# Output-weight row rebuilt from the split float32r weights in a transpose bank, and an uneven tile split for the second sequence's top-k pick

A Trainium2 kernel in raw Bass, reviewed for correctness before it was run.

## The reference

~~~python
import numpy as np
import jax
import jax.numpy as jnp
def _softmax(x, axis=-1):
    return jax.nn.softmax(x, axis=axis)
def _gelu(x):
    return jax.nn.gelu(x, approximate=True)
def _silu(x):
    return jax.nn.silu(x)
def _sigmoid(x):
    return jax.nn.sigmoid(x)
def _layernorm(x, axis=-1, eps=1e-05):
    m = jnp.mean(x, axis=axis, keepdims=True)
    v = jnp.var(x, axis=axis, keepdims=True)
    return (x - m) / jnp.sqrt(v + eps)
def _scatter_add(tgt, idx, src, axis=0):
    return tgt.at[idx].add(src)
def _segment_sum(src, seg, n):
    return jax.ops.segment_sum(src, seg, n)
kernel_name = 'mk_seq_preln_d1_jaxref_r4_f49497'
def setup_inputs(seed: int=0):
    np.random.seed(seed)
    _w = jnp.asarray
    def _L0_attn_setup():
        import jax, jax.numpy as jnp
        import numpy as np
        D_MODEL = 512
        GN_EPS = 1e-05
        key = jax.random.key(seed)
        ks = jax.random.split(key, 6)
        B, T, D = (4, 512, D_MODEL)
        s = 1.0 / np.sqrt(D)
        return {'x': jax.random.normal(ks[0], (B, T, D), dtype=jnp.float32), 'Wr': jax.random.normal(ks[1], (D, D), dtype=jnp.float32) * s, 'Wk': jax.random.normal(ks[2], (D, D), dtype=jnp.float32) * s, 'Wv': jax.random.normal(ks[3], (D, D), dtype=jnp.float32) * s, 'Wo': jax.random.normal(ks[4], (D, D), dtype=jnp.float32) * s, 'decay': jnp.ones((D,), dtype=jnp.float32) * 0.99, 'gn_weight': jnp.ones((D,), dtype=jnp.float32), 'gn_bias': jnp.zeros((D,), dtype=jnp.float32)}
    _L0_attn_in = _L0_attn_setup()
    def _L0_ffn_setup():
        import jax, jax.numpy as jnp
        import numpy as np
        E = 64
        K = 4
        H = 512
        I = 384
        C = 64
        B, S = (1, 512)
        key = jax.random.key(seed)
        ks = jax.random.split(key, 8)
        sh = 1.0 / np.sqrt(H).astype(np.float32)
        si = 1.0 / np.sqrt(I).astype(np.float32)
        return {'x': jax.random.normal(ks[0], (B, S, H), jnp.float32), 'w_router': jax.random.normal(ks[1], (E, H), jnp.float32) * sh, 'w_gate': jax.random.normal(ks[2], (E, H, I), jnp.float32) * sh, 'w_up': jax.random.normal(ks[3], (E, H, I), jnp.float32) * sh, 'w_down': jax.random.normal(ks[4], (E, I, H), jnp.float32) * si, 'w_sh_gate': jax.random.normal(ks[5], (H, I), jnp.float32) * sh, 'w_sh_up': jax.random.normal(ks[6], (H, I), jnp.float32) * sh, 'w_sh_down': jax.random.normal(ks[7], (I, H), jnp.float32) * si}
    _L0_ffn_in = _L0_ffn_setup()
    _d = {'L0_attn_x': _L0_attn_in['x'], 'L0_attn_Wr': _L0_attn_in['Wr'], 'L0_attn_Wk': _L0_attn_in['Wk'], 'L0_attn_Wv': _L0_attn_in['Wv'], 'L0_attn_Wo': _L0_attn_in['Wo'], 'L0_attn_decay': _L0_attn_in['decay'], 'L0_attn_gn_weight': _L0_attn_in['gn_weight'], 'L0_attn_gn_bias': _L0_attn_in['gn_bias'], 'L0_ffn_w_router': _L0_ffn_in['w_router'], 'L0_ffn_w_gate': _L0_ffn_in['w_gate'], 'L0_ffn_w_up': _L0_ffn_in['w_up'], 'L0_ffn_w_down': _L0_ffn_in['w_down'], 'L0_ffn_w_sh_gate': _L0_ffn_in['w_sh_gate'], 'L0_ffn_w_sh_up': _L0_ffn_in['w_sh_up'], 'L0_ffn_w_sh_down': _L0_ffn_in['w_sh_down']}
    _x0 = _d['L0_attn_x']
    _d['L0_attn_x'] = jax.random.normal(jax.random.fold_in(jax.random.key(seed), 1), (2, 1024, 512), dtype=_x0.dtype)
    del _x0
    return _d
def reference(L0_attn_x, L0_attn_Wr, L0_attn_Wk, L0_attn_Wv, L0_attn_Wo, L0_attn_decay, L0_attn_gn_weight, L0_attn_gn_bias, L0_ffn_w_router, L0_ffn_w_gate, L0_ffn_w_up, L0_ffn_w_down, L0_ffn_w_sh_gate, L0_ffn_w_sh_up, L0_ffn_w_sh_down):
    def _L0_attn_ref(x, Wr, Wk, Wv, Wo, decay, gn_weight, gn_bias):
        import jax, jax.numpy as jnp
        import numpy as np
        D_MODEL = 512
        GN_EPS = 1e-05
        B, T, D = x.shape
        r = jax.nn.sigmoid(jnp.einsum('btd,ed->bte', x, Wr))
        k = jnp.einsum('btd,ed->bte', x, Wk)
        v = jnp.einsum('btd,ed->bte', x, Wv)
        d = jax.nn.sigmoid(decay)
        log_decay = jnp.log(jnp.clip(d, 1e-07, None))
        pos = jnp.arange(T, dtype=x.dtype)
        scale = jnp.exp(pos[:, None] * log_decay[None, :])
        scaled = k * v / jnp.clip(scale, 1e-10, None)[None]
        state = jnp.cumsum(scaled, axis=1) * scale[None]
        out = r * state
        mean = jnp.mean(out, axis=(1, 2), keepdims=True)
        var = jnp.mean(jnp.square(out - mean), axis=(1, 2), keepdims=True)
        normed = (out - mean) * jax.lax.rsqrt(var + GN_EPS)
        normed = normed * gn_weight + gn_bias
        return jnp.einsum('btd,ed->bte', normed, Wo)
    def _L0_ffn_ref(x, w_router, w_gate, w_up, w_down, w_sh_gate, w_sh_up, w_sh_down):
        import jax, jax.numpy as jnp
        import numpy as np
        E = 64
        K = 4
        H = 512
        I = 384
        C = 64
        B, S = (1, 512)
        b, s, h = x.shape
        xf = x.reshape(-1, h)
        T = xf.shape[0]
        P = T * K
        logits = xf @ w_router.T
        top_vals, top_idx = jax.lax.top_k(logits, K)
        w_tok = jax.nn.softmax(top_vals.astype(jnp.float32), axis=-1)
        e_flat = top_idx.reshape(-1)
        tok_flat = jnp.repeat(jnp.arange(T), K)
        w_flat = w_tok.reshape(-1)
        order = jnp.argsort(e_flat)
        tok_s = tok_flat[order]
        w_s = w_flat[order]
        counts = jnp.zeros((E,), jnp.int32).at[e_flat].add(1)
        offsets = jnp.cumsum(counts) - counts
        pos = offsets[:, None] + jnp.arange(C)[None, :]
        valid = jnp.arange(C)[None, :] < counts[:, None]
        pos_c = jnp.clip(pos, 0, P - 1)
        tok_ec = tok_s[pos_c]
        w_ec = jnp.where(valid, w_s[pos_c], 0.0)
        x_ec = xf[tok_ec]
        g = jax.nn.silu(jnp.einsum('ech,ehi->eci', x_ec, w_gate))
        u = jnp.einsum('ech,ehi->eci', x_ec, w_up)
        y = jnp.einsum('eci,eih->ech', g * u, w_down)
        contrib = (y * w_ec[..., None]).reshape(-1, h)
        combined = jnp.zeros_like(xf).at[tok_ec.reshape(-1)].add(contrib)
        sg = jax.nn.silu(xf @ w_sh_gate)
        su = xf @ w_sh_up
        combined = combined + sg * su @ w_sh_down
        return combined.reshape(b, s, h)
    x = L0_attn_x
    x = x + _L0_attn_ref(_layernorm(x, axis=-1), L0_attn_Wr, L0_attn_Wk, L0_attn_Wv, L0_attn_Wo, L0_attn_decay, L0_attn_gn_weight, L0_attn_gn_bias)
    x = x + _L0_ffn_ref(_layernorm(x, axis=-1), L0_ffn_w_router, L0_ffn_w_gate, L0_ffn_w_up, L0_ffn_w_down, L0_ffn_w_sh_gate, L0_ffn_w_sh_up, L0_ffn_w_sh_down)
    return x
_drawn_inputs = setup_inputs
def setup_inputs(seed=0):
    import zlib
    import numpy as np
    out = dict(_drawn_inputs(seed))
    spreads = {'L0_attn_decay': (0.9900000095367432, 0.2),
     'L0_attn_gn_weight': (1.0, 0.2),
     'L0_attn_gn_bias': (0.0, 0.1)}
    factors = {}
    for name, (base, spread) in spreads.items():
        noise = np.random.default_rng([zlib.crc32(name.encode()), seed]).standard_normal(out[name].shape)
        drawn = base * np.exp(spread * noise) if base else spread * noise
        out[name] = jnp.asarray(drawn.astype(out[name].dtype))
    for name, factor in factors.items():
        out[name] = (out[name] * factor).astype(out[name].dtype)
    return out
~~~

## The kernel before

This version passed the check below.

Parts that the change does not touch are left out, as marked.

~~~python
from contextlib import ExitStack
import concourse.bass as bass
from concourse import mybir
F32 = mybir.dt.float32
F32R = mybir.dt.float32r
U32 = mybir.dt.uint32
I32 = mybir.dt.int32
BF16 = mybir.dt.bfloat16
ALU = mybir.AluOpType
ACT = mybir.ActivationFunctionType
AX = mybir.AxisListType
P = 128
SEQS, T, D = 2, 1024, 512
TOKENS = SEQS * T
KC = D // P
TILES = T // P
HALF = 512
STEPS = KC * T // HALF
E, TOPK, I, C = 64, 4, 384, 64
IC = I // P
ROW = D + E
LN_EPS = 1e-5
SENTINEL, TAKEN = -3.0e38, -3.3e38
NORMS = 2 * TILES + 1
MEMBER = 4096.0
GROUPS = E // 4
W = KC * I
SLOTS = 3
PIECES = 1
FILL = 2 * PIECES * 16
ADD = 16
LEAD = 4
TAIL = 3
SHARED = TOKENS // P - LEAD
LATE = TOKENS // P - LEAD
def moe_block(nc, x, wr, wk, wv, wo, decay, gn_w, gn_b, w_router, w_gate, w_up, w_down,
              sh_gate, sh_up, sh_down, out):
    xw_dram = nc.dram_tensor("xw_dram", [TOKENS, ROW], F32, kind="Internal").ap()
    xt_dram = nc.dram_tensor("xt_dram", [TOKENS // P, P, D], F32, kind="Internal").ap()
    with ExitStack() as ctx:
        def sem(name):
            return ctx.enter_context(nc.semaphore(name))
        def sem2(name):
            return [sem(f"{name}{u}") for u in range(2)]
        bank = [ctx.enter_context(nc.psum_tensor(f"bank{i}", [P, 512], F32)) for i in range(8)]
        ps_r, ps_k, ps_v, ps_t = bank[0:2], bank[2:4], bank[4:6], bank[6:8]
        ps_y, ps_l, ps_mean = [ps_r[0], ps_v[0], ps_r[1], ps_v[1]], ps_k, ps_k[1]
        ps_g, ps_u, ps_xt, ps_ht, ps_d = bank[0:2], bank[2:4], bank[4], bank[5], bank[6:8]
        ps_tok = ps_ht[:, I:I + P]
        start = (nc.sbuf_base + 63) // 64 * 64
        top = [start]
        def room(size):
            at = top[0]
            top[0] += size
            return at
        def tile(name, shape, dt=F32, at=None):
            size = 4
            for n in shape[1:]:
                size *= n
            return nc.alloc_sbuf_tensor_at(name, shape, dt, offset=room((size + 31) // 32 * 32) if at is None else at)
        K4 = 4 * T
        ident = tile("ident", [P, P])
        ident_half = tile("ident_half", [P, P], BF16)
        mean_mat = tile("mean_mat", [P, P])
        ones = tile("ones", [P, 1])
        minus_half = tile("minus_half", [P, 1])
        dec = tile("dec", [P, 5, KC])
        gnw_sb, gnb_sb = tile("gnw_sb", [P, KC]), tile("gnb_sb", [P, KC])
        ramp_at = room(HALF * 4)
        ramp = tile("ramp", [P, HALF], at=ramp_at)
        router_sb = tile("router_sb", [P, KC, E])
        wo_at = room(2 * KC * D * 4)
        wo_hi, wo_lo = (tile(f"wo_{n}", [P, KC, D], F32R, at=wo_at + i * KC * D * 4) for i, n in enumerate(("hi", "lo")))
        row_w, row_b = tile("row_w", [P, D]), tile("row_b", [P, D])
        w_at = [room(2 * 3 * W * 4) for _ in range(2)]
        assert 3 * 2 * KC * P == 2 * W
        w_parts = tile("w_parts", [P, KC, 3, 2, KC, P], F32R, at=w_at[0])
        w_hi, w_lo = ([w_parts[:, :, i, side, :, :] for i in range(3)] for side in range(2))
        ring_at = w_at[0] + 16 * K4
        RING = 4
# ... lines 81 to 83 left out
        x_at = (xhi_at, w_at[0] + 12 * K4)
        x_hi, x_lo = ([tile(f"x_{part}{h}", [P, KC, HALF], F32R, at=x_at[h] + side * 2 * K4) for h in range(2)]
                      for side, part in enumerate(("hi", "lo")))
        scale_at, inv_at, out_at = room(4 * K4), room(4 * K4), room(8 * K4)
        scale, inv = tile("scale", [P, KC, T], at=scale_at), tile("inv", [P, KC, T], at=inv_at)
        out_hi, out_lo = (tile(f"out_{n}", [P, KC, T], F32R, at=out_at + i * 4 * K4) for i, n in enumerate(("hi", "lo")))
        raw = [tile(f"{n}_raw", [P, KC, D], at=out_at + i * 2 * K4) for i, n in enumerate(("wr", "wv", "wk", "wo"))]
        rx_at, vx_at, st_at = room(K4), room(K4), room(K4)
        r_sb = [tile(f"r_sb{u}", [P, HALF], at=rx_at + u * 2048) for u in range(2)]
# ... lines 93 to 120 left out
        logits = tile("logits", [P, TILES, E + 4], at=logits_at)
        top8 = tile("top8", [P, TILES, 8])
        pick8 = tile("pick8", [P, TILES, 8])
        mask = tile("mask", [P, TILES, E], BF16, at=xn_at)
# ... lines 125 to 164 left out
        ctx.enter_context(nc.sbuf_tensor("arena", [P, (arena_end - nc.sbuf_base + 3) // 4], F32))
# ... lines 166 to 189 left out
        BATCHES = range(3, SHARED + 1, 3)
# ... lines 191 to 213 left out
        xn_turned = sem("xn_turned")
        xhi_ready, xlo_ready = sem("xhi_ready"), sem("xlo_ready")
        inv_ready = sem("inv_ready")
        r_ready, k_ready, v_ready = sem("r_ready"), sem("k_ready"), sem("v_ready")
# ... lines 218 to 232 left out
        x2_stored, xw_stored, xwT_stored = ([sem(f"{n}{i}") for i in range(4)] for n in ("x2_stored", "xw_stored", "xwT_stored"))
        mask_ready, diff_ready, wgt_ready = sem("mask_ready"), sem("diff_ready"), sem("wgt_ready")
        exp_done = sem("exp_done")
        wgt_stored = sem("wgt_stored")
# ... lines 237 to 253 left out
        def xin_place(n):
            if n < TILES and n not in (4, 5):
                i = n % 6
                return ring[i], ring_full[i], 16 * (n // 6 + 1)
            if n < TILES:
                return xin[n % 2], xin_full[n % 2], 16
            i, u = divmod(n - TILES, 3)
            return xin[u], xin_full[u], 16 * (i + 1 + (u < 2))
        def xc_place(n):
            i = n % RING if n < TILES else (n - TILES) // 2
            before = 2 if i < 2 else 1
            return x2[n], ring_full[i], 16 * (before + (n // RING if n < TILES else TILES // RING) + 1)
        def tile_part(x, n):
            h, i = divmod(n % TILES, TILES // 2)
            return x[h][:, :, i * P:(i + 1) * P]
        def split(ap, k):
            return ap[:, k, :].rearrange("p (c m) -> p c m", m=P)
        def turned_after(s):
            return {0: (4,), 1: (5, 6), 2: (7,)}.get(s, ())
        class Steps:
            def __init__(self, eng, s):
                self.eng, self.s, self.base, self.n = eng, s, 0, 0
            def then(self, ins, apart=False):
                self.n += 1
                ins.then_inc(self.s, 1)
                self.eng.wait_ge(self.s, self.base + self.n)
                if apart:
                    self.eng.nop(nofuse=True)
        block = ctx.enter_context(nc.Block())
        @block.sync
        def _(sp):
# ... lines 285 to 287 left out
            def load_matrix(p, k):
                if k < 2 and p > SLOTS:
                    sp.wait_ge((g_ready, u_ready)[k][p % 2], p // 2 - 1)
                fill_matrix(sp, p, k)
# ... lines 292 to 303 left out
            for i, w in enumerate((wr, wv, wk)):
                sp.dma_start(raw[i][:, :, :], w.rearrange("(p c) n -> p c n", c=KC)).then_inc(raw_in[i], 16)
            sp.dma_start(gnw_sb[:, :], gn_w.rearrange("(c p) -> p c", p=P), allow_slow_non_contiguous=True).then_inc(vectors_in, 16)
            sp.dma_start(gnb_sb[:, :], gn_b.rearrange("(c p) -> p c", p=P), allow_slow_non_contiguous=True).then_inc(vectors_in, 16)
            sp.dma_start(raw[3][:, :, :], wo.rearrange("(c p) n -> p c n", p=P)).then_inc(raw_in[3], 16)
            for n in range(4, 6):
                load_x(n, xin_place)
# ... lines 311 to 365 left out
            for p in range(4, 2 * GROUPS):
                if p > 4:
                    load_down(p - 2)
                if p % 2 and 2 <= (p - 3) // 2 < SHARED:
                    load_shared_tile((p - 3) // 2)
                for k in range(2):
# ... lines 372 to 375 left out
        def _(pool):
            seq = Steps(pool, pool_seq)
            pool.iota(pos_i[:, :], pattern=[[1, T]], base=0, channel_multiplier=0).then_inc(const_ready, 1)
            pool.memset(minus_half[:, :], -0.5)
            pool.memset(ident[:, :], 0.0).then_inc(ident_steps, 1)
            pool.wait_ge(ident_steps, 1)
            pool.affine_select(out=ident[:, :], in_=ident[:, :], compare_op=ALU.not_equal, fill=1.0,
                               base=0, pattern=[[-1, P]], channel_multiplier=1).then_inc(ident_steps, 1)
            norms = [0]
            def powers(count):
                for _ in range(count):
                    n = norms[0]
                    pool.wait_ge(var_ready, n + 1)
                    pool.tensor_tensor(rstd[n % 4][:, :], var_eps[n % 4][:, :], minus_half[:, :],
                                       ALU.pow).then_inc(rstd_ready, 1)
                    norms[0] += 1
            powers(1)
            pool.memset(mean_mat[:, :], 1.0 / P)
            pool.memset(ones[:, :], 1.0).then_inc(const_ready, 1)
            powers(3)
            for i in (0, 2):
                for c in range(KC):
                    if c == 0:
                        pool.wait_ge(hi_ready, i + 1)
                    ins = pool.tensor_tensor(w_lo[i][:, :, c, :], split(raw[i], c), w_hi[i][:, :, c, :].bitcast(F32), ALU.subtract)
                ins.then_inc(lo_ready, 1)
            powers(2)
            def scale_step(s):
                u, b, c = s % 2, s // STEPS, s % KC
                h = s % STEPS // KC
                t = slice(h * HALF, (h + 1) * HALF)
                pool.wait_ge(vcopy_done, s + 1)
                if b == 0:
# ... lines 409 to 412 left out
            def out_low(s):
                u, c, h = s % 2, s % KC, s % STEPS // KC
                t = slice(h * HALF, (h + 1) * HALF)
                pool.wait_ge(outhi_done, s + 1)
                pool.tensor_tensor(out_lo[:, c, t], r_sb[u][:, :], out_hi[:, c, t].bitcast(F32),
                                   ALU.subtract).then_inc(outlo_done, 1)
            def add_row(n):
                b = n // TILES
# ... lines 421 to 424 left out
            def mask_weights(b):
                pool.wait_ge(exp_done, b + 1)
                pool.wait_ge(mask_ready, 2 * (b + 1))
                pool.tensor_tensor(wgt[:, :, :], wgt[:, :, :], mask[:, :, :], ALU.mult).then_inc(masked, 1)
            def scale_weights(b):
                pool.wait_ge(sums_ready, b + 1)
                pool.tensor_tensor(wgt[:, :, :], wgt[:, :, :], wsum[:, :, :].to_broadcast([P, TILES, E]),
                                   ALU.mult).then_inc(wgt_ready, 1)
            def shift_x():
                u = norms[0] % 4
                i, turned = divmod(norms[0] - TILES - 2, 2)
                if i >= 2:
                    pool.wait_ge(*((xn_ready, TILES + i) if turned else (xw_ready, i - 1)))
# ... lines 438 to 444 left out
            for s in range(STEPS):
# ... lines 446 to 448 left out
                if s == 1:
# ... lines 450 to 453 left out
                    pool.iota(ramp[:, :], pattern=[[-1, HALF]], base=TOKENS, channel_multiplier=0,
                              allow_small_or_imprecise_dtypes=True).then_inc(const_ready, 1)
                if s:
                    out_low(s - 1)
# ... lines 458 to 532 left out
        def _(act):
            def turned_x(n):
# ... lines 535 to 538 left out
                act.activation(tile_part(x_hi, n), ps_t[bank_n][:, :].rearrange("p (c t) -> p c t", c=KC),
                               ACT.Copy).then_inc(xhi_ready, 1)
            def step(s):
                u = s % 2
# ... lines 543 to 552 left out
                if s == STEPS:
                    act.wait_ge(xw_turned, TILES)
                    for i in range(4):
                        act.wait_ge(xw_stored[i], 16 * TILES // 4)
                act.activation(v_sb[u][:, :], ps_v[u][:, :], ACT.Copy).then_inc(vcopy_done, 1)
            def out_high(s):
                u, c, h = s % 2, s % KC, s % STEPS // KC
# ... lines 560 to 563 left out
                if s == STEPS:
                    act.wait_ge(y_ready, TILES)
                act.activation(out_hi[:, c, h * HALF:(h + 1) * HALF], r_sb[u][:, :], ACT.Copy).then_inc(outhi_done, 1)
            def norm_x(n, m):
                u = (TILES + 2 + m) % 4
# ... lines 569 to 580 left out
            def turned_xw(n):
# ... lines 582 to 589 left out
                if n == TILES + 4:
                    act.wait_ge(y_ready, 2 * TILES)
                act.activation(xwT[n][:, :, :], ps_t[n % 2 if b else 0][:, :].rearrange("p (c t) -> p c t", c=KC),
                               ACT.Copy).then_inc(xwT_ready, 1)
            def store_residual(n):
                act.wait_ge(x2_done, n + 1)
# ... lines 596 to 603 left out
                act.wait_ge(xwT_ready, n + 1)
                act.dma_start(xt_dram[n], xwT[n][:, :, :].rearrange("p c t -> p (c t)")).then_inc(xwT_stored[n % 4], 16)
            def take_logits(n):
                act.wait_ge(logit_ready, n + 1)
                if n == TILES:
                    act.wait_ge(mask_ready, 2)
                act.activation(logits[:, n % TILES, 0:E], ps_l[n % 2][:, 0:E], ACT.Copy).then_inc(logit_copied, 1)
            def exponentials(b):
                act.wait_ge(diff_ready, 2 * (b + 1))
                act.activation(wgt[:, :, :], wgt[:, :, :], ACT.Exp).then_inc(exp_done, 1)
            def output_weights():
                act.wait_ge(rows_ready, 1)
                act.activation(row_w[:, :], ps_v[1][:, :], ACT.Copy).then_inc(rows_copied, 1)
                act.wait_ge(rows_ready, 2)
                act.activation(row_b[:, :], ps_k[1][:, :], ACT.Copy).then_inc(rows_copied, 1)
                act.wait_ge(vectors_in, 16 * 2)
                act.wait_ge(raw_in[3], 16)
                for c in range(KC):
                    act.activation(wo_hi[:, c, :], raw[3][:, c, :], ACT.Copy, scale=gnw_sb[:, c:c + 1]).then_inc(wo_hi_ready, 1)
            act.dma_start(dec[:, 0, :], decay.rearrange("(c p) -> p c", p=P),
                          allow_slow_non_contiguous=True).then_inc(dec_in, 16)
            act.wait_ge(dec_in, 16)
            act.activation(dec[:, 1, :], dec[:, 0, :], ACT.Sigmoid).then_inc(setup, 1)
            def high(n):
                act.wait_ge(raw_in[n], 16)
                act.activation(w_hi[n], raw[n][:, :, :].rearrange("p k (c m) -> p c k m", m=P), ACT.Copy).then_inc(hi_ready, 1)
            for n in range(3):
                turned_x(n)
# ... lines 632 to 637 left out
            act.wait_ge(setup, 3)
            act.wait_ge(const_ready, 1)
            for c in range(KC):
                act.activation(scale[:, c, :], pos_i[:, :], ACT.Exp, scale=dec[:, 3, c:c + 1]).then_inc(setup, 1)
            for c in range(KC):
                act.wait_ge(power_ready, c + 1)
                act.activation(inv[:, c, :], inv[:, c, :], ACT.Exp).then_inc(inv_made, 1)
            for s in range(STEPS):
                step(s)
                if s == 0:
                    output_weights()
                else:
                    out_high(s - 1)
                for n in turned_after(s):
                    turned_x(n)
            out_high(STEPS - 1)
            turned_x(TILES)
            norm_x(TILES + 1, 1)
            norm_xw(0)
            for i in range(TILES):
                store_residual(i)
                store_normed(i)
                turned_xw(i)
                store_turned(i)
                if i + 1 < TILES:
                    turned_x(TILES + 1 + i)
                    norm_xw(i + 1)
                if i + 2 < TILES:
                    norm_x(TILES + 2 + i, 3 + 2 * i)
# ... lines 667 to 690 left out
            def turned_tokens(j, u):
                act.wait_ge(xg_turned[u], j + 1)
                need(act, u_ready[1 - u], j + u)
                act.activation(xT[:, :, :], ps_xt[:, :].rearrange("p (c t) -> p c t", c=KC),
                               ACT.Copy).then_inc(xT_ready[u], 1)
            def silu(j, u):
                act.wait_ge(g_ready[u], j + 1)
# ... lines 698 to 703 left out
            def shared_out(t):
                act.wait_ge(d_ready[2], t + LEAD + 1)
                if t >= 3 and t % 3 == 0:
                    act.wait_ge(added, landed(t, 0) + ADD)
                act.activation(yS[:, t % 3, :], ps_d[1][:, :], ACT.Copy).then_inc(yS_ready, 1)
            def pair_out(j, u):
                act.wait_ge(d_ready[u], j + 1)
                need(act, m_ready[1 - u], j + u)
                act.wait_ge(wcol_ready[u], j + 1)
                y_to = (y if in_parts(j, u) else y_whole)[:, :]
                act.activation(y_to, pair_bank(j, u)[:, :], ACT.Copy, scale=wcol[j % 3][u][:, :]).then_inc(y_out[u], 1)
            def group(j):
                first, last, shared = j == 0, j == GROUPS - 1, j <= SHARED
# ... lines 717 to 734 left out
            def shared_turn_copy(t):
                act.wait_ge(gu_turned[2], t + 1)
                need(act, d_ready[2], t)
                act.activation(guT[1][:, :, :], ps_xt[:, 0:I].rearrange("p (c t) -> p c t", c=IC),
                               ACT.Copy).then_inc(guT_ready[2], 1)
            silu_shared(0)
            silu_shared(1)
# ... lines 742 to 753 left out
        def _(dve):
# ... lines 755 to 782 left out
            def x_low(n):
                bank_n = n % 2 if n < TILES else 1
                dve.wait_ge(xhi_ready, n + 1)
                if n == TILES:
                    dve.wait_ge(k_ready, STEPS)
                dve.tensor_tensor(tile_part(x_lo, n), ps_t[bank_n][:, :].rearrange("p (c t) -> p c t", c=KC),
                                  tile_part(x_hi, n).bitcast(F32), ALU.subtract).then_inc(xlo_ready, 1)
            def invert(s):
                c, h = s % KC, s // KC
                t = slice(h * HALF, (h + 1) * HALF)
                dve.tensor_scalar(inv[:, c, t], inv[:, c, t], 1e10, None, ALU.min).then_inc(inv_ready, 1)
            def step(s):
                u, c, h = s % 2, s % KC, s % STEPS // KC
                dve.wait_ge(k_ready, s + 1)
                dve.wait_ge(vscaled, s + 1)
                dve.tensor_tensor(kv[:, :], ps_k[u][:, :], v_sb[u][:, :], ALU.mult).then_inc(kv_done, 1)
                dve.wait_ge(kv_done, s + 1)
                seq.then(dve.tensor_tensor_scan(state[u][:, :], ones[:, :].to_broadcast([P, HALF]), kv[:, :],
                                                0.0 if h == 0 else carry[:, c:c + 1], ALU.mult, ALU.add))
                if h == 0:
# ... lines 803 to 811 left out
            def partition_variance(b):
                dve.wait_ge(gmean_ready, 2 * b + 1)
                dve.wait_ge(gpart_ready, 2 * b + 1)
                seq.then(dve.tensor_copy(gtmp[:, 0:1], ps_mean[:, 0:1]))
                seq.then(dve.tensor_tensor(gtmp[:, 1:2], gmv[:, 0:1], gtmp[:, 0:1], ALU.subtract))
                dve.scalar_tensor_tensor(out=gtmp[:, 2:3], in0=gtmp[:, 1:2], scalar=gtmp[:, 1:2], in1=gmv[:, 1:2],
                                         op0=ALU.mult, op1=ALU.add).then_inc(gpart_ready, 1)
# ... lines 819 to 821 left out
            def sequence_row(b):
                seq.then(dve.tensor_copy(grstd[:, :], take_power()[:, :]))
                seq.then(dve.tensor_tensor(grow[:, :], gtmp[:, 0:1], grstd[:, :], ALU.mult))
                if b == 0:
                    dve.wait_ge(rows_copied, 2)
                seq.then(dve.tensor_scalar(row[:, :], row_w[:, :], grow[:, :], None, ALU.mult))
                dve.tensor_tensor(row[:, :], row_b[:, :], row[:, :], ALU.subtract).then_inc(row_ready, 1)
            def residual(n):
                dve.wait_ge(y_ready, n + 1)
                dve.wait_ge(xrow_done, n + 1)
                dve.scalar_tensor_tensor(out=x2[n][:, :], in0=ps_y[n % 4][:, :], scalar=grstd[:, :], in1=x2[n][:, :],
                                         op0=ALU.mult, op1=ALU.add).then_inc(x2_done, 1)
                dve.wait_ge(x2_done, n + 1)
                row_stats(x2[n], shifted=n < TILES)
            def second_norm(n):
                normalise(x2[n], xw[n]).then_inc(xw_ready, 1)
            def take_logits(n):
                dve.wait_ge(logit_ready, n + 1)
                dve.tensor_copy(logits[:, n % TILES, 0:E], ps_l[n % 2][:, 0:E]).then_inc(logit_copied, 1)
            def pick(b, h):
                tiles = slice(h * TILES // 2, (h + 1) * TILES // 2)
                dve.wait_ge(logit_copied, b * TILES + tiles.stop)
                for i in range(tiles.start, tiles.stop):
                    dve.max(top8[:, i, :], logits[:, i, 0:E]).then_inc(dve_seq, 1)
                    seq.n += 1
                dve.wait_ge(dve_seq, seq.n)
                seq.then(dve.tensor_copy(pick8[:, tiles, 0:TOPK], top8[:, tiles, 0:TOPK]))
                dve.wait_ge(xn_turned, 2 * TILES)
                need(dve, wgt_stored, 16 * b)
                dve.tensor_tensor(wgt[:, tiles, :], logits[:, tiles, 0:E],
                                  top8[:, tiles, 0:1].to_broadcast([P, TILES // 2, E]), ALU.subtract).then_inc(diff_ready, 1)
                dve.wait_ge(diff_ready, 2 * b + h + 1)
                for i in range(tiles.start, tiles.stop):
                    dve.match_replace(logits[:, i, :], pick8[:, i, :], logits[:, i, :], TAKEN).then_inc(dve_seq, 1)
                    seq.n += 1
                dve.wait_ge(dve_seq, seq.n)
                dve.tensor_scalar(mask[:, tiles, :], logits[:, tiles, 0:E], TAKEN, None, ALU.is_equal).then_inc(mask_ready, 1)
                seq.then(dve.memset(logits[:, tiles, E:], SENTINEL))
            def make_keys(b):
                dve.wait_ge(mask_turned, 2 * (b + 1))
                dve.scalar_tensor_tensor(out=key[:, 0:HALF], in0=ps_t[0][:, :], scalar=MEMBER, in1=ramp[:, :],
                                         op0=ALU.mult, op1=ALU.add).then_inc(keys_made, 1)
                dve.wait_ge(keys_made, b + 1)
            def best_rounds(b, rounds):
                keys = key[:, 0:HALF + b * C]
                for k in rounds:
                    found = best[:, 8 * k:8 * k + 8] if b else key[:, HALF + 8 * k:HALF + 8 * k + 8]
                    if b and k == C // 8 - 1:
                        dve.max(found, keys).then_inc(best_ready, 1)
                        dve.wait_ge(best_ready, 1)
# ... lines 872 to 894 left out
            for c in range(KC):
                ins = dve.tensor_tensor(w_lo[1][:, :, c, :], split(raw[1], c), w_hi[1][:, :, c, :].bitcast(F32), ALU.subtract)
            ins.then_inc(v_lo_ready, 1)
            dve.wait_ge(setup, 3)
# ... lines 899 to 906 left out
            invert(0)
            dve.wait_ge(const_ready, 2)
            for s in range(STEPS):
                if s + 1 < STEPS:
                    invert(s + 1)
                if s in (1, 2):
                    for c in (2 * s - 2, 2 * s - 1):
                        dve.wait_ge(wo_hi_ready, c + 1)
                        dve.scalar_tensor_tensor(out=wo_lo[:, c, :], in0=raw[3][:, c, :], scalar=gnw_sb[:, c:c + 1],
                                                 in1=wo_hi[:, c, :].bitcast(F32), op0=ALU.mult,
                                                 op1=ALU.subtract).then_inc(wo_lo_ready, 1)
                step(s)
                for n in turned_after(s):
# ... lines 920 to 943 left out
            take_logits(TILES - 1)
            dve.wait_ge(const_ready, 3)
            seq.then(dve.tensor_scalar(ramp[E:P, :], ramp[E:P, :], -float(HALF), None, ALU.add))
            for s in range(STEPS, 2 * STEPS):
# ... lines 948 to 1030 left out
            def low_part(j, u):
# ... lines 1032 to 1034 left out
                dve.scalar_tensor_tensor(out=y_low[:, :], in0=pair_bank(j, u)[:, :], scalar=wcol[j % 3][u][:, :],
                                         in1=y[:, :].bitcast(F32), op0=ALU.mult, op1=ALU.subtract).then_inc(ylow_ready[u], 1)
            def columns(j, u):
                k = j * 4 + D + 2 * u
# ... lines 1039 to 1043 left out
            def group(j):
# ... lines 1045 to 1047 left out
                turn_copy(j, 0)
                if shared and not first:
                    low_part(j - 1, 1)
                columns(j, 1)
# ... lines 1052 to 1072 left out
        @block.tensor
        def _(pe):
            def turn_x(n):
                pe.wait_ge(xn_ready, n + 1)
                need(pe, xlo_ready, n - 1 if n < TILES else n)
                bank_n = n % 2 if n < TILES else 1
                for c in range(KC):
                    ins = pe.transpose(ps_t[bank_n][:, c * P:(c + 1) * P], chunk(xn[n % 2][:, :], c), ident[:, :])
                ins.then_inc(xn_turned, 1)
            def output_rows():
                pe.wait_ge(vectors_in, 16 * 2)
                pe.wait_ge(raw_in[3], 16)
                for ps, vector in ((ps_v[1], gnw_sb), (ps_k[1], gnb_sb)):
                    for c in range(KC):
                        ins = pe.matmul(ps[:, :], vector[:, c:c + 1].to_broadcast([P, P]), raw[3][:, c, :],
                                        start=(c == 0), stop=(c == KC - 1))
                    ins.then_inc(rows_ready, 1)
            def first_of_second(i, half):
                if half == 0:
                    pe.wait_ge(xlo_ready, TILES + TILES // 2)
                    pe.wait_ge(x2_done, KC + 1 + i)
                    need(pe, (sig_done, vcopy_done)[i], STEPS - 1)
                parts = []
                for k in range(KC):
                    hi, lo = w_hi[i][:, 0, k, :], w_lo[i][:, 0, k, :]
                    parts += [(hi, x_hi[0][:, k, :]), (hi, x_lo[0][:, k, :]), (lo, x_hi[0][:, k, :])]
                size = len(parts) // 2
                for n in range(half * size, (half + 1) * size):
                    w, xp = parts[n]
                    ins = pe.matmul((ps_r, ps_v)[i][0][:, :], w, xp, start=(n == 0), stop=(n == 2 * size - 1))
                if half:
                    ins.then_inc((r_ready, v_ready)[i], 1)
            def step(s):
# ... lines 1106 to 1108 left out
                if s == STEPS + 1:
                    pe.wait_ge(x2_done, TILES)
                    pe.wait_ge(logit_copied, TILES)
                if s % STEPS in (0, KC):
                    pe.wait_ge(xlo_ready, s // STEPS * TILES + (h + 1) * TILES // 2)
                for i, (ps, free, ready) in enumerate(((ps_r, sig_done, r_ready), (ps_v, vcopy_done, v_ready),
                                                       (ps_k, kv_done, k_ready))):
                    if s == STEPS and i < 2:
                        continue
                    if s == 0:
                        pe.wait_ge(hi_ready, i + 1)
                    need(pe, free, s - 1)
                    if s == 1 and i:
                        pe.wait_ge(rows_copied, i)
                    parts = []
                    for k in range(KC):
                        hi, lo = w_hi[i][:, c, k, :], w_lo[i][:, c, k, :]
                        parts += [(hi, x_hi[h][:, k, :]), (hi, x_lo[h][:, k, :]), (lo, x_hi[h][:, k, :])]
                    if s == 0:
                        parts = parts[0::3] + parts[1::3] + parts[2::3]
                    for n, (w, xp) in enumerate(parts):
                        if s == 0 and n == 2 * KC:
                            pe.wait_ge((lo_ready, v_lo_ready, lo_ready)[i], (1, 1, 2)[i])
                        ins = pe.matmul(ps[u][:, :], w, xp, start=(n == 0), stop=(n == len(parts) - 1))
                    ins.then_inc(ready, 1)
            def average(b, n):
# ... lines 1135 to 1137 left out
            def project(n):
# ... lines 1139 to 1145 left out
                parts = []
                for c in range(KC):
                    hi, lo = out_hi[:, c, i * P:(i + 1) * P], out_lo[:, c, i * P:(i + 1) * P]
                    parts += [(hi, wo_hi[:, c, :]), (hi, wo_lo[:, c, :]), (lo, wo_hi[:, c, :])]
                for m, (o, w) in enumerate(parts):
                    ins = pe.matmul(ps_y[n % 4][:, :], o, w, start=(m == 0), stop=(m == len(parts) - 1))
                ins.then_inc(y_ready, 1)
            def turn_xw(n):
                b = n // TILES
                bank_n = n % 2 if b else 0
                pe.wait_ge(xw_ready, n + 1)
                if n == 0:
                    pe.wait_ge(xlo_ready, TILES - 1)
                elif b and n < TILES + 2:
                    pe.wait_ge(keys_made, 1)
                else:
                    pe.wait_ge(xwT_ready, n - 1 if b else n)
                for c in range(KC):
                    ins = pe.transpose(ps_t[bank_n][:, c * P:(c + 1) * P], chunk(xw[n][:, :], c), ident[:, :])
                ins.then_inc(xw_turned, 1)
            def router(n):
                pe.wait_ge(xwT_ready, n + 1)
                if n % TILES < 2:
                    pe.wait_ge(kv_done, (n // TILES + 1) * STEPS)
                else:
                    pe.wait_ge(logit_copied, n - 1)
                for c in range(KC):
                    ins = pe.matmul(ps_l[n % 2][:, 0:E], xwT[n][:, c, :], router_sb[:, c, :],
                                    start=(c == 0), stop=(c == KC - 1))
                ins.then_inc(logit_ready, 1)
            def turn_masks(b, h):
                pe.wait_ge(const_ready, 3)
                pe.wait_ge(xlo_ready, 2 * TILES)
                pe.wait_ge(xwT_ready, (b + 1) * TILES)
                pe.wait_ge(mask_ready, 2 * b + h + 1)
                for i in range(TILES // 2):
                    ins = pe.matmul(ps_t[0][h * E:(h + 1) * E, i * P:(i + 1) * P], mask[:, h * (TILES // 2) + i, :],
                                    ident_half[:, :], start=True, stop=True)
                ins.then_inc(mask_turned, 1)
            def move_best():
                pe.wait_ge(best_ready, 1)
                pe.matmul(ps_u[0][0:E, 0:C], ident[:, E:P], best[:, :], start=True, stop=True).then_inc(best_moved, 1)
            pe.wait_ge(ident_steps, 2)
            for n in range(4):
                turn_x(n)
            for s in range(STEPS):
                step(s)
                if s == 0:
                    output_rows()
                for n in turned_after(s):
                    turn_x(n)
            pe.wait_ge(wo_lo_ready, KC)
            pe.wait_ge(const_ready, 2)
            def first_projections(b):
                project(b * TILES)
                project(b * TILES + 1)
                average(b, 0)
                average(b, 1)
                if b == 0:
                    turn_x(TILES)
                project(b * TILES + 2)
                project(b * TILES + 3)
            first_projections(0)
            pe.wait_ge(router_in, 16)
            for i in range(TILES):
                if i + 4 < TILES:
                    project(i + 4)
                if i:
                    router(i - 1)
                if i >= KC:
# ... lines 1216 to 1233 left out
            def late_product(t, w, chunks=range(KC)):
                ps, ready = ((ps_g[1], g_ready[2]), (ps_u[1], u_ready[2]))[w]
                need(pe, (sg_ready, gu_ready)[w][2], t)
                for c in chunks:
                    ins = pe.matmul(ps[:, 0:I], xwT[LATE + t][:, c, :], sh_gu[w][:, c, :],
                                    start=(c == 0), stop=(c == KC - 1))
                if c == KC - 1:
                    ins.then_inc(ready, 1)
            def shared_product(t, w):
                pe.wait_ge(xS_full[t % 2], 16 * (t // 2 + 1))
                ps, ready = ((ps_g[1], g_ready[2]), (ps_u[1], u_ready[2]))[w]
                pe.wait_ge((sg_ready, gu_ready)[w][2], t + LEAD)
                for c in range(KC):
                    ins = pe.matmul(ps[:, 0:I], xS[t % 2][:, c, :], sh_gu[w][:, c, :],
                                    start=(c == 0), stop=(c == KC - 1))
                ins.then_inc(ready, 1)
            def turn_shared(t, ps):
                pe.wait_ge(gu_ready[2], t + 1)
                if t < TAIL:
# ... lines 1253 to 1255 left out
                for c in range(IC):
                    ins = pe.transpose(ps[:, c * P:(c + 1) * P], chunk(gu[1][:, :], c, IC), ident[:, :])
                ins.then_inc(gu_turned[2], 1)
            def down_shared(t):
# ... lines 1260 to 1372 left out
_ARGS = ["L0_attn_x", "L0_attn_Wr", "L0_attn_Wk", "L0_attn_Wv", "L0_attn_Wo", "L0_attn_decay", "L0_attn_gn_weight",
         "L0_attn_gn_bias", "L0_ffn_w_router", "L0_ffn_w_gate", "L0_ffn_w_up", "L0_ffn_w_down",
         "L0_ffn_w_sh_gate", "L0_ffn_w_sh_up", "L0_ffn_w_sh_down"]
_SWAPPED = {"L0_attn_Wr", "L0_attn_Wk", "L0_attn_Wv", "L0_attn_Wo", "L0_ffn_w_router"}
def kernel(**inputs):
# ... lines 1378 to 1383 left out
    for name in _ARGS:
# ... lines 1385 to 1391 left out
        args.append(nc.dram_tensor(f"in_{name}", a.shape, _mybir.dt.from_np(a.dtype), kind="ExternalInput").ap())
    shape = inputs["L0_attn_x"].shape
    out = nc.dram_tensor("out_dram", (shape[0] * shape[1], shape[2]), F32, kind="ExternalOutput").ap()
# ... lines 1395 to 1398 left out
~~~

## The change

The gain-weighted row of the output projection no longer occupies `ps_v[1]` in the first step. It is computed later as a ones vector times `wo_hi` plus `wo_lo` in float32r, in the idle bank `ps_t[0]`, which shortens the slow fp32 work early in the kernel. A float32r column `ones_r` is added for that product. Separately, the second sequence's expert pick is split six tiles and two instead of four and four, so less work remains after the last logits arrive.

~~~diff
--- before.py
+++ after.py
@@ -62,8 +62,9 @@
         ident = tile("ident", [P, P])
         ident_half = tile("ident_half", [P, P], BF16)
         mean_mat = tile("mean_mat", [P, P])
         ones = tile("ones", [P, 1])
+        ones_r = tile("ones_r", [P, 1], F32R)
         minus_half = tile("minus_half", [P, 1])
         dec = tile("dec", [P, 5, KC])
         gnw_sb, gnb_sb = tile("gnw_sb", [P, KC]), tile("gnb_sb", [P, KC])
         ramp_at = room(HALF * 4)
@@ -267,8 +268,11 @@
             h, i = divmod(n % TILES, TILES // 2)
             return x[h][:, :, i * P:(i + 1) * P]
         def split(ap, k):
             return ap[:, k, :].rearrange("p (c m) -> p c m", m=P)
+        def picked(b, h):
+            cut = (TILES // 2, 3 * TILES // 4)[b]
+            return slice(h * cut, TILES if h else cut)
         def turned_after(s):
             return {0: (4,), 1: (5, 6), 2: (7,)}.get(s, ())
         class Steps:
             def __init__(self, eng, s):
@@ -391,8 +395,10 @@
                     norms[0] += 1
             powers(1)
             pool.memset(mean_mat[:, :], 1.0 / P)
             pool.memset(ones[:, :], 1.0).then_inc(const_ready, 1)
+            pool.wait_ge(const_ready, 1)
+            pool.tensor_copy(ones_r[:, :], ones[:, :])
             powers(3)
             for i in (0, 2):
                 for c in range(KC):
                     if c == 0:
@@ -612,10 +618,8 @@
                 act.wait_ge(diff_ready, 2 * (b + 1))
                 act.activation(wgt[:, :, :], wgt[:, :, :], ACT.Exp).then_inc(exp_done, 1)
             def output_weights():
                 act.wait_ge(rows_ready, 1)
-                act.activation(row_w[:, :], ps_v[1][:, :], ACT.Copy).then_inc(rows_copied, 1)
-                act.wait_ge(rows_ready, 2)
                 act.activation(row_b[:, :], ps_k[1][:, :], ACT.Copy).then_inc(rows_copied, 1)
                 act.wait_ge(vectors_in, 16 * 2)
                 act.wait_ge(raw_in[3], 16)
                 for c in range(KC):
@@ -650,8 +654,10 @@
                     out_high(s - 1)
                 for n in turned_after(s):
                     turned_x(n)
             out_high(STEPS - 1)
+            act.wait_ge(rows_ready, 2)
+            act.activation(row_w[:, :], ps_t[0][:, :], ACT.Copy).then_inc(rows_copied, 1)
             turned_x(TILES)
             norm_x(TILES + 1, 1)
             norm_xw(0)
             for i in range(TILES):
@@ -838,9 +844,9 @@
             def take_logits(n):
                 dve.wait_ge(logit_ready, n + 1)
                 dve.tensor_copy(logits[:, n % TILES, 0:E], ps_l[n % 2][:, 0:E]).then_inc(logit_copied, 1)
             def pick(b, h):
-                tiles = slice(h * TILES // 2, (h + 1) * TILES // 2)
+                tiles = picked(b, h)
                 dve.wait_ge(logit_copied, b * TILES + tiles.stop)
                 for i in range(tiles.start, tiles.stop):
                     dve.max(top8[:, i, :], logits[:, i, 0:E]).then_inc(dve_seq, 1)
                     seq.n += 1
@@ -848,9 +854,9 @@
                 seq.then(dve.tensor_copy(pick8[:, tiles, 0:TOPK], top8[:, tiles, 0:TOPK]))
                 dve.wait_ge(xn_turned, 2 * TILES)
                 need(dve, wgt_stored, 16 * b)
                 dve.tensor_tensor(wgt[:, tiles, :], logits[:, tiles, 0:E],
-                                  top8[:, tiles, 0:1].to_broadcast([P, TILES // 2, E]), ALU.subtract).then_inc(diff_ready, 1)
+                                  top8[:, tiles, 0:1].to_broadcast([P, tiles.stop - tiles.start, E]), ALU.subtract).then_inc(diff_ready, 1)
                 dve.wait_ge(diff_ready, 2 * b + h + 1)
                 for i in range(tiles.start, tiles.stop):
                     dve.match_replace(logits[:, i, :], pick8[:, i, :], logits[:, i, :], TAKEN).then_inc(dve_seq, 1)
                     seq.n += 1
@@ -1081,13 +1087,20 @@
                 ins.then_inc(xn_turned, 1)
             def output_rows():
                 pe.wait_ge(vectors_in, 16 * 2)
                 pe.wait_ge(raw_in[3], 16)
-                for ps, vector in ((ps_v[1], gnw_sb), (ps_k[1], gnb_sb)):
-                    for c in range(KC):
-                        ins = pe.matmul(ps[:, :], vector[:, c:c + 1].to_broadcast([P, P]), raw[3][:, c, :],
-                                        start=(c == 0), stop=(c == KC - 1))
-                    ins.then_inc(rows_ready, 1)
+                for c in range(KC):
+                    ins = pe.matmul(ps_k[1][:, :], gnb_sb[:, c:c + 1].to_broadcast([P, P]), raw[3][:, c, :],
+                                    start=(c == 0), stop=(c == KC - 1))
+                ins.then_inc(rows_ready, 1)
+            def output_row_w():
+                pe.wait_ge(xlo_ready, TILES)
+                pe.wait_ge(const_ready, 3)
+                for c in range(KC):
+                    for part in (wo_hi, wo_lo):
+                        ins = pe.matmul(ps_t[0][:, :], ones_r[:, :].to_broadcast([P, P]), part[:, c, :],
+                                        start=(c == 0 and part is wo_hi), stop=(c == KC - 1 and part is wo_lo))
+                ins.then_inc(rows_ready, 1)
             def first_of_second(i, half):
                 if half == 0:
                     pe.wait_ge(xlo_ready, TILES + TILES // 2)
                     pe.wait_ge(x2_done, KC + 1 + i)
@@ -1117,10 +1130,10 @@
                         continue
                     if s == 0:
                         pe.wait_ge(hi_ready, i + 1)
                     need(pe, free, s - 1)
-                    if s == 1 and i:
-                        pe.wait_ge(rows_copied, i)
+                    if s == 1 and i == 2:
+                        pe.wait_ge(rows_copied, 1)
                     parts = []
                     for k in range(KC):
                         hi, lo = w_hi[i][:, c, k, :], w_lo[i][:, c, k, :]
                         parts += [(hi, x_hi[h][:, k, :]), (hi, x_lo[h][:, k, :]), (lo, x_hi[h][:, k, :])]
@@ -1154,9 +1167,9 @@
                 b = n // TILES
                 bank_n = n % 2 if b else 0
                 pe.wait_ge(xw_ready, n + 1)
                 if n == 0:
-                    pe.wait_ge(xlo_ready, TILES - 1)
+                    pe.wait_ge(rows_copied, 2)
                 elif b and n < TILES + 2:
                     pe.wait_ge(keys_made, 1)
                 else:
                     pe.wait_ge(xwT_ready, n - 1 if b else n)
@@ -1177,10 +1190,11 @@
                 pe.wait_ge(const_ready, 3)
                 pe.wait_ge(xlo_ready, 2 * TILES)
                 pe.wait_ge(xwT_ready, (b + 1) * TILES)
                 pe.wait_ge(mask_ready, 2 * b + h + 1)
-                for i in range(TILES // 2):
-                    ins = pe.matmul(ps_t[0][h * E:(h + 1) * E, i * P:(i + 1) * P], mask[:, h * (TILES // 2) + i, :],
+                for n in range(picked(b, h).start, picked(b, h).stop):
+                    half, i = divmod(n, TILES // 2)
+                    ins = pe.matmul(ps_t[0][half * E:(half + 1) * E, i * P:(i + 1) * P], mask[:, n, :],
                                     ident_half[:, :], start=True, stop=True)
                 ins.then_inc(mask_turned, 1)
             def move_best():
                 pe.wait_ge(best_ready, 1)
@@ -1199,8 +1213,10 @@
             def first_projections(b):
                 project(b * TILES)
                 project(b * TILES + 1)
                 average(b, 0)
+                if b == 0:
+                    output_row_w()
                 average(b, 1)
                 if b == 0:
                     turn_x(TILES)
                 project(b * TILES + 2)
~~~

## The check

The check is the build for the chip, then a run in the instruction-level simulator with its race detector on. The run must end, and the outputs must be finite and agree with the reference within bounds. The ways it can end:

A. it passes
B. a data race: two accesses to the same memory (SBUF, PSUM or DRAM) that nothing orders, a PSUM bank conflict among them
C. a semaphore race: a wait that different increments can meet, or an increment or clear that is not ordered with a wait and can change what the wait sees
D. deadlock or hang: instructions wait on each other for ever, whether the build finds the cycle, the simulator stops, or the run times out
E. NaN or inf turns up in an output or on the way
F. wrong values: finite, but they differ from the reference by more than the check allows
G. a read of memory that was never written or still holds another tile's data, or an access out of bounds
H. the build refuses the kernel: no space, an operand or instruction that the hardware rules do not allow, or a check of the builder such as low-precision accumulation
I. the chip stops the program with an error

## The review, before the run

**`ones` to `ones_r` on Pool.** This place deserves the least trust. `const_ready` counts three Pool instructions:
- the `pos_i` iota raises it to 1;
- `pool.memset(ones[:, :], 1.0).then_inc(const_ready, 1)` raises it to 2;
- the `ramp` iota raises it to 3.

Other readers agree with this count. ACT waits for 1 before using `pos_i`, and DVE waits for 2 before the scan that reads `ones`.

The new lines are `pool.wait_ge(const_ready, 1)` and `pool.tensor_copy(ones_r[:, :], ones[:, :])`. The iota, Pool's first instruction, already met that wait. It therefore says nothing about the memset of `ones` issued directly before it, and no other wait stands between the write and the read. The threshold needed is 2.

Program order on one engine is not treated as enough anywhere else in this kernel, PE's matmuls and transposes apart:
- the memset of `ident` increments `ident_steps`, and Pool waits for it before `affine_select`;
- `minus_half` is covered by that same later wait;
- DVE waits on its own `kv_done`, `diff_ready` and `x2_done`;
- the `Steps` class exists for this purpose.

The Trainium skill's VectorE page also says that a same-engine read after a write needs a semaphore. One mitigating point is that each Q7 core reads only partitions it wrote itself, so silicon may well give 1.0. A race detector that asks for semaphore order would still report memset against copy.

**`ones_r` to PE.** `output_row_w` waits `const_ready` 3. The ramp iota follows the copy on Pool, so this read is ordered.

**`ps_t[0]`.** `pe.wait_ge(xlo_ready, TILES)` covers all eight `x_low` reads, and each of those follows the matching ACT read through `xhi_ready`. The row is copied out after `rows_ready` 2. `turn_xw(0)`, the next writer, waits `rows_copied` 2. `turn_x(TILES)` uses `ps_t[1]`. Safe.

**Row counts.** `rows_ready` reaches 1 from `output_rows` and 2 from `output_row_w`. `rows_copied` reaches 1 from `row_b` and 2 from `row_w`. Step 1 waits for 1 only for `ps_k[1]`; `ps_v[1]` no longer holds a row. `sequence_row(0)` still waits for 2. Safe.

**Cycle check.** ACT blocks on `rows_ready` 2 only after `out_high(STEPS - 1)`. PE reaches the product after `project(0)`, `project(1)` and `average(0, 0)`. In the visible code, none of these needs a later ACT instruction. `wo_lo_ready` has already been awaited.

**Row values.** The sum over channels of `wo_hi + wo_lo` is the gain times the weight, the same row as before, replicated by the ones matrix. The split keeps the low part, so the numerics should hold. Both operands are float32r, and a zero-step fp32 stationary operand was already accepted.

**Pick split.** For b=0, `picked` gives 0–4 and 4–8. For b=1 it gives 0–6 and 6–8. Each pair covers all eight tiles once, and the broadcast length follows the slice.

`turn_masks` places tile n at rows `n // 4 * E` and columns `n % 4 * P`, which is the old layout. Every matmul has `start=True`, and `make_keys` still waits for both parts. `mask_ready`, `diff_ready` and `mask_turned` still rise twice per sequence.

`pick(1, 0)` now waits `logit_copied` 14 instead of 12. This would deadlock if its omitted call site came before work that tiles 12 and 13 need. ACT's `take_logits` has a special wait at `n == TILES`, which suggests that ACT supplies the second sequence. `turn_masks(1, …)` already waits for all 16 `xwT_ready`. A cycle looks unlikely but is not fully closed.

**Reuse of `mask` and `wgt`.** `need(dve, wgt_stored, 16 * b)` follows the first sequence's masking and scaling, so the wider first write is safe.

**Space.** `ones_r` adds 32 bytes per partition, a small risk because the arena limit is not shown.

Chances: A 23%, B 60%, C 3%, D 6%, E 1%, F 2%, G 1%, H 3%, I 1%.

Forecast: B

## The result

The version failed with a data race.

~~~text
RaceCondition: Single-core race (core 0)
READ(ones_52) without proper synchronization with prior op WRITE(ones_52) which is Pool instruction #12, but this READ is only synchronized with Pool instructions through #8.
Prior Instruction I-608 :  PL Memset out=[dt.float32@ones_52_set:[[1, 128], [1, 1]]] mode=Const constant=1065353216  update:S[const_ready]++1
Current Instruction I-610 :  PL TensorCopy wait:S[const_ready]>=1 out=[dt.float32r@ones_r_53_set:[[1, 128], [1, 1]]] in=[dt.float32@ones_52_set:[[1, 128], [1, 1]]] 
~~~

## The repair

A later version passed the same check. Against the failing version:

~~~diff
--- before.py
+++ after.py
@@ -390,19 +390,19 @@
                 for _ in range(count):
                     n = norms[0]
                     pool.wait_ge(var_ready, n + 1)
                     pool.tensor_tensor(rstd[n % 4][:, :], var_eps[n % 4][:, :], minus_half[:, :],
                                        ALU.pow).then_inc(rstd_ready, 1)
                     norms[0] += 1
             powers(1)
             pool.memset(mean_mat[:, :], 1.0 / P)
             pool.memset(ones[:, :], 1.0).then_inc(const_ready, 1)
-            pool.wait_ge(const_ready, 1)
+            pool.wait_ge(const_ready, 2)
             pool.tensor_copy(ones_r[:, :], ones[:, :])
             powers(3)
             for i in (0, 2):
                 for c in range(KC):
                     if c == 0:
                         pool.wait_ge(hi_ready, i + 1)
                     ins = pool.tensor_tensor(w_lo[i][:, :, c, :], split(raw[i], c), w_hi[i][:, :, c, :].bitcast(F32), ALU.subtract)
                 ins.then_inc(lo_ready, 1)
             powers(2)
~~~

## Why

**The fault.** The change adds a read of `ones` on Pool directly after the write of `ones` on the same engine:

- `pool.memset(ones[:, :], 1.0).then_inc(const_ready, 1)`
- `pool.wait_ge(const_ready, 1)`
- `pool.tensor_copy(ones_r[:, :], ones[:, :])`

The wait names the right semaphore but the wrong value. The visible increments of `const_ready` all come from Pool, in this order:

- the `pos_i` iota at the head of the Pool program raises it to 1;
- the memset of `ones` raises it to 2;
- the `ramp` iota, later in the Pool program at `if s == 1:`, raises it to 3.

The iota alone meets a wait for 1. When the copy passes that wait, nothing shows that the memset has completed. `ones` is then written by one instruction and read by the next with no order between them.

**The message.** The tool folds the wait into the copy: `PL TensorCopy wait:S[const_ready]>=1`. Its prior instruction is the memset, printed with `update:S[const_ready]++1`. The memset is Pool instruction #12, and the copy is synchronised with Pool only through #8.

If waits take no number, as the folded form suggests, the numbers can be counted back from #12 over the printed code. The `mean_mat` memset is #11, the first `pow` is #10, `affine_select` is #9 and the memset of `ident` is #8. Pool waits for #8 with `pool.wait_ge(ident_steps, 1)`. On that count the wait for `const_ready` 1 added nothing, because the iota stands earlier than #8. The numbering is an inference from the message; the missing order is stated by the message itself.

This is a data race and not a semaphore race. The visible increments of `const_ready` come from one engine in order, and the wait is well defined. It only asks for too little.

**The repair.** One line changes: `pool.wait_ge(const_ready, 1)` becomes `pool.wait_ge(const_ready, 2)`. The second increment belongs to the memset of `ones`. The third belongs to the `ramp` iota, which stands behind the copy on the same engine and cannot supply the missing count. A value of 2 therefore means that the memset has completed.

This cures the fault, because the copy now waits for the instruction that produces its input. It cannot hang on itself, since the memset precedes the wait in Pool's program and needs nothing from the copy.

**What has nothing to do with it.** The repair leaves the rest of the change as it was:

- `output_row_w` and its use of `ps_t[0]`;
- the reordered `rows_ready` and `rows_copied` counts;
- the `picked` split and the new layout loop in `turn_masks`;
- the extra 32 bytes for `ones_r`.

The later version passed the same check with all of these in place, so none of them is a second fault that the check can see.

**What is not settled.** The run stopped on the race report, so it does not show which value the copy would have taken.

## On a chip

Nothing shown settles whether the chip would read a stale `ones`. The Trainium skill's GPSIMD Engine Reference says that consecutive Pool instructions do not synchronise the Q7 cores with each other, and names as the hazard a read of partitions that a different core wrote; here both instructions cover the same 128 partitions in a `[P, 1]` column, so each core reads what it wrote itself. Were a stale value other than 1.0 read, it would pass through `ones_r` into `row_w` and make that row wrong; no printed step would report it.

## The review in hindsight

The review was right in both cause and letter. The deciding step was to list every increment of `const_ready` in Pool's order and set the wait beside the list: "The iota, Pool's first instruction, already met that wait." From there it named the needed value, 2, which is the repair.

It also closed the neighbouring doubts correctly. The `ps_t[0]` reuse, the row counts and the mask layout all stood unchanged in the version that passed. The possible cycle around `pick(1, 0)`, which it left open, did not occur there either.

Two supports were weaker than they sounded. "Program order on one engine is not treated as enough anywhere else in this kernel" claims more than the printed lines can show, since parts of the Pool program are left out. The page it cited for same-engine reads made its measurements on VectorE and ScalarE, not on Pool; the GPSIMD page is the one that speaks of Pool, and it names a hazard between different cores. Neither changed the forecast.

## What to carry to other kernels

When a wait is added on a semaphore that several instructions raise, list the increments and check that the threshold cannot be reached without the producer's own increment, that of a later compute instruction or a drain on its engine, or that of an instruction whose engine had already waited for the producer. A count in program order does not show this where the increments come from different engines or DMAs that nothing orders. A wait that an earlier increment already meets does not order the producer, even when it names the right semaphore. Check this also when the producer is the instruction directly before on the same engine, because the race detector here did not accept program order on Pool as synchronisation.
